# A change to a kernel

A Trainium2 kernel in raw Bass. Each change is traced through the code before it is run; then its result is given, and at the end why.

## The inputs

The reference program's inputs, by name, type and shape:

~~~text
x: float32 [32, 128, 128]
ctx_1024: float32 [32, 128, 128]
L0_attn_W_q: float32 [128, 128]
L0_attn_W_k: float32 [128, 128]
L0_attn_W_v: float32 [128, 128]
L0_attn_W_o: float32 [128, 128]
L0_attn_W_down_kv: float32 [128, 32]
L0_attn_W_up_k: float32 [32, 128]
L0_attn_W_up_v: float32 [32, 128]
L0_xattn_Wv: float32 [128, 128]
L0_xattn_bv: float32 [128]
L0_xattn_Wo: float32 [128, 128]
L0_xattn_bo: float32 [128]
L0_ffn_ln_g: float32 [128]
L0_ffn_ln_b: float32 [128]
L0_ffn_router_w: float32 [128, 8]
L0_ffn_eg: float32 [8, 128]
L0_ffn_eb: float32 [8, 128]
L0_ffn_W1: float32 [8, 128, 512]
L0_ffn_b1: float32 [8, 512]
L0_ffn_W2: float32 [8, 128, 512]
L0_ffn_b2: float32 [8, 512]
L0_ffn_Wo: float32 [8, 512, 128]
L0_ffn_bo: float32 [8, 128]
~~~

## The kernel

This version passes the check below. Parts that the changes do not touch are left out, as marked.

~~~python
import math
from contextlib import ExitStack
import concourse.bass as bass
from concourse import mybir
F32 = mybir.dt.float32
I32 = mybir.dt.int32
U32 = mybir.dt.uint32
ALU = mybir.AluOpType
ACT = mybir.ActivationFunctionType
AX = mybir.AxisListType
P = 128
EPS = 1e-5
LAMBDA = 0.01
NEG = -3.0e38
def decoder_layer(nc, x, ctx_in, W_q, W_k, W_v, W_o, W_down, W_upk, W_upv, xWv, xbv, xWo, xbo,
                  ln_g, ln_b, router, eg, eb, W1, b1, W2, b2, Wo, bo, out):
    B, S, D = x.shape
# ... lines 18 to 23 left out
    CH = HID // P
# ... lines 25 to 45 left out
    with ExitStack() as es:
        def sb(name, shape, dt=F32):
            return es.enter_context(nc.sbuf_tensor(name, shape, dt))
        def sem(name):
            return es.enter_context(nc.semaphore(name))
        xall = sb("xall", [P, B, D])
# ... lines 52 to 56 left out
        ident = sb("ident", [P, P])
        ones = sb("ones", [P, P])
        earlier = sb("earlier", [P, P]); first = sb("first", [P, P])
# ... lines 60 to 69 left out
        mhalf = sb("mhalf", [P, 4])
        eps_col = sb("eps_col", [P, 4])
# ... lines 72 to 107 left out
        both = sb("both", [P, E])
# ... lines 109 to 114 left out
        ps_s = es.enter_context(nc.psum_tensor("ps_s", [P, 2, 4, S], F32))
        ps_t = es.enter_context(nc.psum_tensor("ps_t", [P, 2, 512], F32))
        ps_a = es.enter_context(nc.psum_tensor("ps_a", [P, 512], F32))
        ps_m = es.enter_context(nc.psum_tensor("ps_m", [P, 3, 4, P], F32))
        heads_bank = [ps_s[:, 0], ps_s[:, 1]] + [ps_t[:, k, :].rearrange("p (j s) -> p j s", j=4) for k in range(2)]
        mix_v, mix_s = ps_a[:, 0:S], ps_a[:, S:2 * S]
        m0a, m0b, m0c = ps_m[:, 0, 0, :], ps_m[:, 0, 1, :], ps_m[:, 0, 2, :]
        m1a, m1b = ps_m[:, 1, 0, :], ps_m[:, 1, 1, :]
        m2a, m2b, m2c, m2d = ps_m[:, 2, 0, :], ps_m[:, 2, 1, :], ps_m[:, 2, 2, 0:E], ps_m[:, 2, 2, E:2 * E]
        m2e, late_o = ps_m[:, 2, 2, 2 * E:3 * E], ps_m[:, 2, 3, :]
# ... lines 125 to 142 left out
        ginv = sem("ginv"); gA_ready = sem("gA_ready")
        o_done = sem("o_done"); oT_ready = sem("oT_ready"); x_out = sem("x_out")
        stat2 = sem("stat2"); mean2 = sem("mean2"); eps2 = sem("eps2"); nm_ready = sem("nm_ready"); nm1_ready = sem("nm1_ready"); gained = sem("gained"); scaled = sem("scaled"); rstd2 = sem("rstd2"); x2_ready = sem("x2_ready")
        xc_ready = sem("xc_ready"); xf_ready = sem("xf_ready")
        stat4 = sem("stat4"); mean4 = sem("mean4"); eps4 = sem("eps4"); rstd4 = sem("rstd4"); xhat_ready = sem("xhat_ready")
        f_trans = sem("f_trans"); fT_ready = sem("fT_ready"); routed = sem("routed")
        top_ready = sem("top_ready"); logits_read = sem("logits_read"); oh_ready = sem("oh_ready")
        both_ready = sem("both_ready"); ranked = sem("ranked"); cum_ready = sem("cum_ready"); chosen = sem("chosen")
        rank_read = sem("rank_read"); row_ready = sem("row_ready")
        line_ends = sem("line_ends"); eps5 = sem("eps5"); picked = sem("picked")
        def before(eng, s, v):
            if v > 0:
                eng.wait_ge(s, v)
        def experts(rows, b):
            return rows[:, b, D + 1:D + 1 + E].bitcast(U32)
        def ever(b):
            return 0 <= b < B
        def upto(eng, s, b):
            before(eng, s, min(b, B - 1) + 1)
        first_step = -2
        AT_ONCE = 3
        def spreads(b):
            return len(range(AT_ONCE + (b - AT_ONCE) % 2, b, 2))
        euler = sb("euler", [P, B // 4]); gate1 = sb("gate1", [P, B]); gate2 = sb("gate2", [P, B])
        cnt = sb("cnt", [P, E]); need = sb("need", [P, E, 2 * MAXT])
        ntiles = sb("ntiles", [P, E]); used = sb("used", [P, E]); tile_end = sb("tile_end", [P, E]); base = sb("base", [P, E])
        lowest = sb("lowest", [P, E])
        halved = sb("halved", [P, 2, E]); over = sb("over", [P, E]); row0 = sb("row0", [P, E])
        fbase = sb("fbase", [P, E + 1]); hbase = sb("hbase", [P, E + 1])
        line = sb("line", [P, 2, 2, E + 2]); rise = sb("rise", [P, 2, 2, E + 1])
        begun = sb("begun", [P, TILES, E + 1]); work = sb("work", [1, 2, TILES, E + 1])
        ecol = sb("ecol", [P, TILES]); texp = sb("texp", [1, TILES], I32)
        srow_f = sb("srow_f", [1, 2, TILES]); srow = sb("srow", [1, TILES], I32)
        rt = sem("rt"); rt_gap = sem("rt_gap"); rt_exp = sem("rt_exp"); rt_cnt = sem("rt_cnt"); rt_tab = sem("rt_tab")
        w1t = sb("w1t", [P, 2, HID]); w2t = sb("w2t", [P, 2, HID]); wot = sb("wot", [P, 2, CH, D])
        xst = sb("xst", [P, 2, 2, RW])
        mine = sb("mine", [P, 2]); dest = sb("dest", [P, TILES, 2], U32)
        prt = sb("prt", [P, 3, PRM]); bot = sb("bot", [P, 3, D])
        xg = sb("xg", [P, 2, TILE])
        x2c = sb("x2c", [P, CH, TILE]); sil = sb("sil", [P, CH, TILE]); hid = sb("hid", [P, 2, CH, TILE])
        yt = sb("yt", [P, 2, 2, D])
        w_in = [sem("w_in0"), sem("w_in1")]; wo_in = [sem("wo_in0"), sem("wo_in1")]; s_in = [sem("s_in0"), sem("s_in1")]
        p_in = sem("p_in"); b_in = sem("b_in"); s_trans = sem("s_trans"); xg_ready = sem("xg_ready")
        up = sem("up"); biased = sem("biased"); clipped = sem("clipped"); silued = sem("silued")
# ... lines 187 to 193 stand in the diff
        gates_ready = sem("gates_ready"); spread = sem("spread"); summed = sem("summed")
        stat5 = sem("stat5"); mean5 = sem("mean5"); rstd5 = sem("rstd5")
        nm5_ready = sem("nm5_ready"); fin_ready = sem("fin_ready")
        diag = [call[:, :, :], xhat[:, :, 0:D]]
        def last_bank(k):
            if k in (2, 3):
                return ps_t[:, k - 2, :].rearrange("p (a d) -> p a d", d=D)
            if k == 4:
                return ps_a[:, :].rearrange("p (a d) -> p a d", d=D)
            return ps_s[:, k, :, :] if k < 2 else ps_m[:, k - 5, :, :]
        def sum_bank(t):
            return last_bank(t % 8)[:, t // 8, :]
        MIXED = 8
        banks = [ps_s[:, 0], ps_s[:, 1]] + [ps_t[:, k, :].rearrange("p (a b) -> p a b", a=4) for k in (1, 0)]
        ps_x2 = [t[:, 0:2, :].rearrange("p a b -> p (a b)") for t in banks]
        ps_x1 = [t[:, 2:4, :].rearrange("p a b -> p (a b)") for t in banks]
        def ps_y(n):
            return ps_m[:, 1 if n < MIXED else n % 2, 0:2, :].rearrange("p a b -> p (a b)")
        def ps_x(n):
            return ps_t[:, 0, 0:TILE] if n == 0 else ps_a[:, 0:TILE]
        def tiles(step, first, last):
            for i in range(first, last + 1):
                step(i, i % 2)
        def outs(n):
            return 16 * sum(kind[:max(n, 0)])
        def has(i, lag):
            return 0 <= i - lag < TILES
        with nc.Block() as block:
            @block.sync
            def _(sp):
                sp.dma_start(setup[:, 0, :], W_k).then_inc(ld_kv, 16)
                sp.dma_start(setup[:, 1, :], W_v).then_inc(ld_kv, 16)
                sp.dma_start(setup[:, 4, 0:DL], W_down).then_inc(ld_k, 16)
                sp.dma_start(setup[0:DL, 5, :], W_upk).then_inc(ld_k, 16)
                sp.dma_start(xall[:, 0:1, :], x[0:1].rearrange("b s d -> s b d")).then_inc(ld_x0, 16)
                sp.dma_start(wq[:, :], W_q).then_inc(ld_q, 16)
                sp.dma_start(xall[:, 1:4, :], x[1:4].rearrange("b s d -> s b d")).then_inc(ld_x[0], 16)
                for j in range(GH):
                    sp.dma_start(wo[32 * j:32 * j + 32, :],
                                  W_o.rearrange("(r j d) n -> j r d n", r=GRP, j=GH)[j]).then_inc(ld_wo, 16)
                sp.dma_start(bv_col[:, :], xbv.rearrange("(p a) -> p a", a=1)).then_inc(ld_p, 16)
                sp.dma_start(bo_row[:, :], xbo.rearrange("(a n) -> a n", a=1).to_broadcast([P, D])).then_inc(ld_p, 16)
                sp.dma_start(gain_row[:, :], ln_g.rearrange("(a n) -> a n", a=1).to_broadcast([P, D])).then_inc(ld_p, 16)
                sp.dma_start(offset_row[:, :], ln_b.rearrange("(a n) -> a n", a=1).to_broadcast([P, D])).then_inc(ld_p, 16)
                sp.dma_start(router_w[:, :], router).then_inc(ld_p, 16)
                def spread_keys(b):
                    img = kimg[b % 2]
                    sp.wait_ge(k_ready, b + 1)
                    before(sp, k_spread[b % 2], 16 * spreads(b))
                    sp.dma_start(bass.AP(img.tensor, img.offset, [[KIMG_H, H], [GH * S, HD], [1, S]]),
                                 kT[:, b % 3, :]).then_inc(k_stored, 16)
                    sp.wait_ge(k_stored, 16 * (b + 1 - AT_ONCE))
                    before(sp, scored, b - 2)
                    sp.dma_start(kbd[:, b % 3, :, :].rearrange("p j s -> p (j s)"),
                                 bass.AP(img.tensor, img.offset, [[GH * KIMG_H, P // 32], [GH * S, 32], [1, GH * S]])
                                 ).then_inc(k_spread[b % 2], 16)
                def rows_of_none():
                    sp.wait_ge(rcst, 19)
                    for e in range(E):
# ... lines 253 to 267 left out
                for b in range(B):
# ... lines 269 to 280 left out
                    if b % 4 == 2 and b + 2 < B:
                        n = b + 2
                        sp.dma_start(xall[:, n:n + 4, :], x[n:n + 4].rearrange("b s d -> s b d")).then_inc(ld_x[n // 4 % 2], 16)
# ... lines 284 to 318 left out
                for i, (t, n) in enumerate(LOADS):
# ... lines 320 to 322 left out
                for t in range(0, B, 2):
                    sp.wait_ge(fin_ready, t + 2)
                    sp.dma_start(out[t:t + 2].rearrange("b s d -> s b d"), xall[:, t:t + 2, :]).then_inc(stored, 16)
                sp.wait_ge(stored, 16 * B // 2)
            @block.gpsimd
            def _(pool):
                pool.memset(ident[:, :], 0.0).then_inc(cst, 1)
                pool.wait_ge(cst, 1)
                pool.affine_select(out=ident[:, :], in_=ident[:, :], compare_op=ALU.not_equal, fill=1.0,
# ... lines 332 to 340 left out
                pool.memset(mhalf[:, :], -0.5).then_inc(cst, 1)
                pool.memset(eps_col[:, :], EPS).then_inc(cst, 1)
                pool.memset(shift2[:, 0:1], EPS).then_inc(cst, 1)
                pool.memset(shift2[:, 1:2], EPS * EPS / (1.0 + EPS)).then_inc(cst, 1)
# ... lines 345 to 394 left out
                def rstd1_of(b):
                    pool.wait_ge(mean1, b + 1)
                    before(pool, x1_ready, b)
                    pool.tensor_tensor(rs1[:, :], mv1[:, 1:2], eps_col[:, 0:1], ALU.add).then_inc(eps1, 1)
                    pool.wait_ge(eps1, b + 1)
                    pool.tensor_tensor(rs1[:, :], rs1[:, :], mhalf[:, 0:1], ALU.pow).then_inc(rstd1, 1)
                def rstd2_of(b):
# ... lines 402 to 406 left out
                    pool.tensor_tensor(rs2[:, :], rs2[:, :], mhalf[:, 0:2], ALU.pow).then_inc(rstd2, 1)
                def rstd4_of(b):
                    pool.wait_ge(mean4, b + 1)
                    before(pool, xhat_ready, b)
                    pool.tensor_tensor(rs4[:, :], mv4[:, 1:2], eps_col[:, 0:1], ALU.add).then_inc(eps4, 1)
                    pool.wait_ge(eps4, b + 1)
                    pool.tensor_tensor(rs4[:, :], rs4[:, :], mhalf[:, 0:1], ALU.pow).then_inc(rstd4, 1)
# ... lines 414 to 448 left out
                def gate_powers(k):
                    if k == 0:
                        pool.wait_ge(rt_gap, 1)
                    some = slice(k * B // 4, (k + 1) * B // 4)
                    pool.tensor_tensor(gate2[:, some], euler[:, :], gate1[:, some], ALU.pow).then_inc(rt_exp, 1)
# ... lines 454 to 481 left out
                    beside(i, 1)
                    if has(i, 2):
                        n = i - 2
                        pool.wait_ge(y_ready, n + 1)
                        pool.wait_ge(aimed, n + 1)
                        if n < TILES - 1:
                            before(pool, y_out, outs(n))
                        for a in range(kind[n]):
                            pool.indirect_dma_start(ys_dram[:, :], bass.IndirectOffsetOnAxis(ap=dest[:, n, a:a + 1], axis=0),
                                                    yt[:, par, a, :], None).then_inc(y_out, 16)
                    beside(i, 2)
                def beside(i, place_):
                    if (i, place_) == (0, 1): rstd4_of(B - 4); choices(B - 5)
                    if (i, place_) == (0, 2): scatter(B - 6)
                    if (i, place_) == (1, 1): rstd1_of(B - 1)
                    if (i, place_) == (1, 2): rstd4_of(B - 3); biased_sum(B - 1)
                    if (i, place_) == (2, 0): rstd2_of(B - 2)
                    if (i, place_) == (2, 2): router_rows(B - 2); scatter(B - 5)
                    if (i, place_) == (3, 2): choices(B - 4)
                    if (i, place_) == (4, 2): rstd4_of(B - 2)
                    if (i, place_) == (5, 0): rstd2_of(B - 1)
                    if (i, place_) == (5, 1): router_rows(B - 1)
                    if (i, place_) == (5, 2): scatter(B - 4); choices(B - 3)
                    if (i, place_) == (6, 1): rstd4_of(B - 1)
                    if (i, place_) == (7, 1): choices(B - 2)
                    if (i, place_) == (7, 2): scatter(B - 3)
                    if (i, place_) == (8, 1): choices(B - 1)
                    if (i, place_) == (8, 2): scatter(B - 2)
                    if (i, place_) == (9, 0): total()
                    if (i, place_) == (9, 2): scatter(B - 1)
                    if (i, place_) == (10, 1): gate_powers(0)
                    if (i, place_) == (10, 2): gate_powers(1)
                    if (i, place_) == (11, 1): gate_powers(2)
                    if (i, place_) == (11, 2): gate_powers(3)
                for s in range(first_step, B + 1):
                    if 0 <= s + 2 < AT_ONCE: blocks_of_keys(s + 2)
                    if s == B: expert_step(-1)
                    if ever(s - 3): rstd2_of(s - 3)
                    if ever(s): shift(s)
                    if ever(s - 7): scatter(s - 7)
                    if ever(s - 5) and s < B: choices(s - 5)
                    if ever(s - 2): biased_sum(s - 2)
                    if ever(s - 3): router_rows(s - 3)
                    if ever(s - 1) and s < B: rstd1_of(s - 1)
                    if ever(s - 4) and s < B: rstd4_of(s - 4)
# ... lines 527 to 536 stand in the diff
                    pe.wait_ge(ld_w, 16 * 3)
                    pe.matmul(m2a, setup[0:DL, 0, :], setup[0:DL, 6, :], start=True, stop=True).then_inc(su_p, 1)
                    pe.transpose(m2b, setup[:, 2, :], ident[:, :]).then_inc(su_p, 1)
                    pe.transpose(ps_m[:, 2, 2, :], setup[:, 3, :], ident[:, :]).then_inc(su_p, 1)
                def trans_f(s):
                    b = s - 6
                    upto(pe, x1_ready, s - 3)
                    pe.wait_ge(xf_ready, b + 1)
                    pe.transpose(m0c, xf[:, b % 2, :], ident[:, :]).then_inc(f_trans, 1)
                def trans_c(s):
                    b = s - 3
                    upto(pe, x1_ready, s - 3)
                    pe.wait_ge(ld_c[b // 4 % 2], 16 * (b // 8 + 1))
                    pe.transpose(m0b, call[:, b, :], ident[:, :]).then_inc(c_trans, 1)
                def trans_x(s):
                    b = s + 2
                    upto(pe, x1_ready, s - 3)
                    if b == 0:
                        pe.wait_ge(ld_x0, 16)
                    else:
                        pe.wait_ge(ld_x[b // 4 % 2], 16 * (b // 8 + 1))
                    pe.transpose(m0a, xall[:, b, :], ident[:, :]).then_inc(x_trans, 1)
                def vp(s):
                    b = s - 3
                    upto(pe, xT_ready, s + 2)
                    upto(pe, fT_ready, s - 6)
                    pe.wait_ge(cT_ready, b + 1)
                    pe.matmul(m0b, xwvT[:, :], cT[:, :], start=True, stop=True).then_inc(vp_done, 1)
                def project(s):
                    b = s - 2
                    pe.wait_ge(attT_ready, b + 1)
                    upto(pe, xT_ready, s + 2)
                    upto(pe, cT_ready, s - 3)
                    upto(pe, fT_ready, s - 6)
                    upto(pe, vpT_ready, s - 3)
                    if b == 0:
                        pe.wait_ge(ld_wo, 16 * GH)
                    pe.matmul(m0a, attT[:, :], wo[:, :], start=True, stop=False)
                    pe.matmul(m0a, ident[:, :], xall[:, b, :], start=False, stop=True).then_inc(projected, 1)
                def queries(s):
                    b = s + 2
                    pe.wait_ge(xT_ready, b + 1)
                    upto(pe, v_ready, s - 1)
                    upto(pe, oT_ready, s - 4)
# ... lines 581 to 635 left out
                def second_sum(s):
# ... lines 637 to 642 left out
                    pe.matmul(m2a, ident[:, :], x1b[:, :], start=False, stop=True).then_inc(x_out, 1)
                def scores(b):
# ... lines 645 to 649 left out
                    for i in range(GRP):
# ... lines 651 to 653 left out
                        rows = slice(32 * i, 32 * i + 32)
                        mm = pe.matmul(heads_bank[i], qT[rows, b % 3, :], kbd[rows, b % 3, :, :], start=True, stop=True)
                    mm.then_inc(scored, 1)
                def trans_p(b, i):
                    pe.wait_ge((exped0, exped1)[i // 2], b + 1)
                    upto(pe, decayq[i], b + 1)
                    for j in range(4):
                        mm = pe.transpose(heads_bank[i][:, j, :], sc[:, 2 * (b % 2) + i // 2, 4 * (i % 2) + j, :], ident[:, :])
# ... lines 662 to 697 left out
                def p_down(i, c, par):
# ... lines 699 to 711 left out
                    for a in range(kind[i]):
                        mm = pe.matmul(ps_y(i)[:, a * P:(a + 1) * P], hid[:, par, c, a * P:(a + 1) * P], wot[:, par, c, :],
                                       start=(c == 0 and a == 0), stop=(c == CH - 1), skip_group_check=True)
                    mm.then_inc(down, 1)
                def rows(n):
# ... lines 717 to 724 left out
                    for a in range(kind[n]):
                        mm = pe.transpose(ps_x(n)[:, a * P:(a + 1) * P], xst[:, par, a, 0:D], ident[:, :])
                    mm.then_inc(s_trans, 1)
                def beside(i, c):
                    if (i, c) == (0, 0): trans_f(B + 1); trans_c(B + 1)
                    if (i, c) == (0, 1): gram_of(B + 1); logits(B + 1); vp(B + 1)
                    if (i, c) == (0, 3): project(B + 1)
                    if (i, c) == (1, 1): second_out(B + 1)
                    if (i, c) == (1, 3): ranks(B + 1); second_sum(B + 1)
                    if (i, c) == (2, 0): trans_f(B + 2); trans_c(B + 2)
                    if (i, c) == (2, 1): vp(B + 2)
                    if (i, c) == (3, 0): gram_of(B + 2); logits(B + 2)
                    if (i, c) == (4, 0): second_out(B + 2)
                    if (i, c) == (4, 2): ranks(B + 2); second_sum(B + 2)
                    if (i, c) == (5, 0): trans_f(B + 3)
                    if (i, c) == (5, 2): logits(B + 3)
                    if (i, c) == (6, 0): trans_f(B + 4)
                    if (i, c) == (6, 1): ranks(B + 3)
                    if (i, c) == (6, 3): logits(B + 4)
                    if (i, c) == (7, 0): trans_f(B + 5)
                    if (i, c) == (7, 2): ranks(B + 4)
                    if (i, c) == (8, 0): logits(B + 5)
                    if (i, c) == (8, 3): ranks(B + 5)
                    if (i, c) == (9, 2): all_counts()
                def expert_step(i):
                    par = i % 2
                    for c in range(CH):
                        if has(i, 0):
                            p_up(i, c, par)
                        if has(i, 1) and not (c == 0 and i < MIXED):
                            if c == 1 and i < MIXED:
                                p_down(i - 1, 0, 1 - par)
                            p_down(i - 1, c, 1 - par)
                        if c == 1 and has(i, -1):
                            rows(i + 1)
                        beside(i, c)
                pe.wait_ge(cst, 2)
                pe.wait_ge(su_v, 1)
                pe.transpose(ps_s[:, 0, 0, :], setup[:, 0, :], ident[:, :]).then_inc(su_p, 1)
                pe.wait_ge(su_a, 1)
                pe.wait_ge(ld_k, 16 * 2)
                pe.matmul(ps_s[0:DL, 0, 0, :], setup[:, 4, 0:DL], setup[:, 1, :], start=True, stop=True).then_inc(su_p, 1)
                trans_x(first_step)
                pe.wait_ge(su_a, 2)
                pe.matmul(m1a, setup[0:DL, 0, :], setup[0:DL, 5, :], start=True, stop=True).then_inc(su_p, 1)
                pe.wait_ge(su_a, 3)
                for s in range(first_step, B + 1):
                    if ever(s): scores(s)
# ... lines 773 to 779 stand in the diff
                    if ever(s - 3): vp(s)
                    if ever(s + 2): queries(s)
                    if ever(s - 1): trans_p(s - 1, 0)
                    if ever(s - 2): project(s)
                    if ever(s - 1): trans_p(s - 1, 1)
                    if ever(s): values(s)
                    if ever(s - 1): trans_p(s - 1, 2)
                    if ever(s - 3): second_out(s)
                    if ever(s - 1): trans_p(s - 1, 3)
                    if ever(s - 6): ranks(s)
                    if ever(s - 3): second_sum(s)
                    if ever(s - 1): mix(s - 1, 0)
                    if ever(s - 1): mix(s - 1, 1)
                    if ever(s - 1): mix(s - 1, 2)
                    if s == B: rows(0)
                    if ever(s - 1): mix(s - 1, 3)
                    if ever(s - 1): mix_sums(s - 1)
                for i in range(TILES + 1):
                    expert_step(i)
                assert (TILES - 1) % 2 == 0
                pe.wait_ge(y_sum, TILES - 1)
                for k in (4, 7, 6, 0, 1, 2, 3, 5):
                    if k == 5:
                        pe.wait_ge(y_sum, TILES)
                    pe.matmul(last_bank(k), ident[:, :], xall[:, k:B:8, :], start=True, stop=False, skip_group_check=True)
                pe.wait_ge(spread, 1)
# ... lines 806 to 812 stand in the diff
            @block.scalar
            def _(act):
                def copy(out, in_):
                    return act.activation(out, in_, ACT.Copy)
                act.wait_ge(zeroed, 1)
                copy(gex[:, 0:1], zrow[:, 0:1])
# ... lines 819 to 827 stand in the diff
                    copy(xwoT[:, :], ps_m[:, 2, 2, :]).then_inc(su_a, 1)
                def group0(s):
                    upto(act, f_trans, s - 6)
                    upto(act, c_trans, s - 3)
                    upto(act, x_trans, s + 2)
                def copy_x(b):
                    group0(b - 2)
                    before(act, v_done, b - 2)
                    copy(xT[:, b % 3, :], m0a).then_inc(xT_ready, 1)
                def copy_c(b):
                    group0(b + 3)
                    before(act, vp_done, b)
                    copy(cT[:, :], m0b).then_inc(cT_ready, 1)
                def copy_f(b):
                    group0(b + 6)
                    before(act, routed, b)
                    copy(xfT[:, :], m0c).then_inc(fT_ready, 1)
                def copy_vp(b):
                    act.wait_ge(vp_done, b + 1)
                    before(act, o_done, b)
                    if b == 0:
                        act.wait_ge(ld_p, 16 * 5)
                    act.activation(vpT[:, :], m0b, ACT.Identity, bias=bv_col[:, 0:1]).then_inc(vpT_ready, 1)
                def copy_q(b):
                    act.wait_ge(q_done, b + 1)
                    act.wait_ge(k_done, b + 1)
                    before(act, scored, b - 2)
                    copy(qT[:, b % 3, :], m1a).then_inc(q_ready, 1)
                def copy_k(b):
                    act.wait_ge(q_done, b + 1)
                    act.wait_ge(k_done, b + 1)
                    if 3 <= b < AT_ONCE + 3:
                        act.wait_ge(k_made, b - 2)
                    before(act, k_stored, 16 * (b - 2 - AT_ONCE))
                    copy(kT[:, b % 3, :], m1b).then_inc(k_ready, 1)
                def copy_v(b):
                    act.wait_ge(v_done, b + 1)
                    upto(act, o_done, b - 3)
                    before(act, mixed, b - 1)
                    rows = vpad[:, b % 2, :].rearrange("p (r w) -> p r w", r=GRP)[:, :, 0:GH * 32]
                    copy(rows.rearrange("p r (j c) -> p r j c", j=GH)[:, :, :, 0:HD],
                         m1a.rearrange("p (r j d) -> p r j d", r=GRP, j=GH)).then_inc(v_ready, 1)
                def copy_o(b):
                    act.wait_ge(o_done, b + 1)
# ... lines 872 to 874 left out
                def exp_heads(b):
                    slot = 2 * (b % 2)
                    act.wait_ge(maxed0, b + 1)
                    for h in range(HALF):
                        done = act.activation(sc[:, slot, h, :], sc[:, slot, h, :], ACT.Exp, bias=rowmax[:, slot, h:h + 1])
# ... lines 880 to 884 left out
                def second_weights(b):
                    act.wait_ge(ginv, b + 1)
                    before(act, o_done, b)
                    act.activation(gA[:, :], gex[:, :], ACT.Copy, scale=gsum[:, 0:1]).then_inc(gA_ready, 1)
                def norm1(b):
# ... lines 890 to 893 left out
                    act.activation(x1[:, b % 2, :], m0a, ACT.Identity, bias=nm1[:, 0:1], scale=rs1[:, 0:1]).then_inc(x1_ready, 1)
                def norm4(b):
                    act.wait_ge(xf_ready, b + 1)
                    act.wait_ge(nm_ready, b + 1)
                    act.activation(xhat[:, b, 0:D], xf[:, b % 2, :], ACT.Identity, bias=nm4[:, 0:1],
                                   scale=rs4[:, 0:1]).then_inc(xhat_ready, 1)
# ... lines 900 to 903 left out
                def gram_exp(b):
                    act.wait_ge(gmax_ready, b + 1)
                    before(act, gA_ready, b)
                    act.activation(gex[:, :], gm[:, :], ACT.Exp, bias=gmax[:, 0:1], accum_out=gsum[:, 0:1]).then_inc(gexp, 1)
                def diagonals(k):
# ... lines 909 to 913 left out
                    for m in range(3 * k, min(3 * k + 3, 2 * B)):
                        done = act.activation(diag[m % 2][:, m // 2, :], ident[:, :], ACT.Copy,
                                              scale=(gate1, gate2)[m % 2][:, m // 2:m // 2 + 1])
                        if m == 2 * B - 1:
                            done.then_inc(spread, 1)
                def bias(i, c, par):
# ... lines 920 to 923 left out
                    act.activation(x2c[:, c, 0:w], ps_x2[c][:, 0:w], ACT.Identity,
                                   bias=prt[:, i % 3, 2 + CH + c:3 + CH + c]).then_inc(biased, 1)
# ... lines 926 to 945 left out
                    if (i, place) == (6, 2): norm4(B - 2)
                    if (i, place) == (7, 1): copy_f(B - 1)
                    if (i, place) == (8, 1): norm4(B - 1)
                def expert_step(i):
                    par = i % 2
                    if has(i, 0):
                        act.wait_ge(p_in, i + 1)
                        bias(i, 0, par)
                    if has(i, 1):
                        silu(i - 1, 1)
                    beside(i, 1)
                    if has(i, 0):
                        bias(i, 1, par)
                        if i >= FULL:
                            diagonals(i - FULL)
                        beside(i, 2)
                        bias(i, 2, par)
                        silu(i, 0)
                        beside(i, 3)
                        bias(i, 3, par)
                        beside(i, 4)
                act.wait_ge(su_p, 1)
                copy(setup[:, 1, :], ps_s[:, 0, 0, :]).then_inc(su_a, 1)
                act.wait_ge(su_p, 2)
                copy(setup[0:DL, 0, :], ps_s[0:DL, 0, 0, :]).then_inc(su_a, 1)
                copy_x(0)
                act.wait_ge(su_p, 3)
                copy(wkf[:, :], m1a).then_inc(su_a, 1)
                for s in range(first_step, B + 2):
                    if ever(s + 1) and s > -1: copy_x(s + 1)
                    if ever(s - 2): exp_half(s - 2)
                    if ever(s - 4): copy_vp(s - 4)
                    if ever(s + 1): copy_k(s + 1)
                    if ever(s + 1): copy_q(s + 1)
                    if ever(s - 4): gram_exp(s - 4)
                    if ever(s - 2): copy_p(s - 2, 0)
                    if ever(s - 4): second_weights(s - 4)
                    if ever(s - 7): norm4(s - 7)
                    if ever(s - 2): copy_p(s - 2, 1)
                    if ever(s - 4): copy_o(s - 4)
                    if ever(s - 2): copy_p(s - 2, 2)
                    if ever(s - 2): copy_p(s - 2, 3)
                    if ever(s - 1): copy_v(s - 1)
                    if ever(s - 3): norm1(s - 3)
# ... lines 990 to 1003 stand in the diff
                dve.wait_ge(ld_kv, 16 * 2)
                dve.tensor_tensor(setup[:, 0, :], setup[:, 0, :], setup[:, 1, :], ALU.add).then_inc(su_v, 1)
                dve.wait_ge(cst, 3)
                dve.tensor_copy(gm[:, :], setup[:, 7, :].bitcast(I32)).then_inc(su_v, 1)
                dve.memset(vpad[:, :, :], 0.0)
                dve.memset(pick[:, :], 0.0).then_inc(su_v, 1)
                dve.wait_ge(su_v, 3)
                dve.memset(pick[:, :].rearrange("p (r w) -> p r w", r=GRP)[:, :, 0:HD], 1.0).then_inc(picked, 1)
                dve.scalar_tensor_tensor(out=setup[:, 7, :], in0=gm[:, :], scalar=-1.0, in1=gm[:, :],
                                         op0=ALU.mult, op1=ALU.max).then_inc(su_v, 1)
                dve.wait_ge(su_a, 4)
                dve.tensor_scalar(decay[:, :], decay[:, :], SCALE, None, ALU.mult).then_inc(su_v, 1)
                dve.wait_ge(su_v, 5)
                dve.wait_ge(cst, 10)
                def decayed_scores(b, i):
                    dve.wait_ge(scored, b + 1)
                    before(dve, p_trans[i], b - 1)
                    j = 4 * (i % 2)
                    dve.tensor_tensor(sc[:, 2 * (b % 2) + i // 2, j:j + 4, :], heads_bank[i],
                                      decay[:, :].unsqueeze(1).to_broadcast([P, 4, S]), ALU.mult).then_inc(decayq[i], 1)
                def row_max(b, half):
                    slot = 2 * (b % 2) + half
                    dve.wait_ge(decayq[2 * half], b + 1)
                    dve.wait_ge(decayq[2 * half + 1], b + 1)
                    if half == 0:
                        before(dve, exped0, b - 1)
                    else:
                        before(dve, shifted, b - 1)
                    dve.tensor_reduce(rowmax[:, slot, :], sc[:, slot], AX.X, ALU.max,
                                      negate=True).then_inc((maxed0, maxed1)[half], 1)
                def sums(b):
                    dve.wait_ge(mixed, b + 1)
                    before(dve, attT_ready, b)
                    dve.reciprocal(rinv[:, :], mix_s).then_inc(sums_inv, 1)
                def heads(b):
                    dve.wait_ge(sums_inv, b + 1)
                    before(dve, projected, b)
                    dve.tensor_tensor(attT[:, :], mix_v, rinv[:, :], ALU.mult).then_inc(attT_ready, 1)
                def stats1(b):
                    dve.wait_ge(projected, b + 1)
                    before(dve, mean1, b)
                    dve.bn_stats(st1[:, :], m0a).then_inc(stat1, 1)
                def aggr1(b):
                    dve.wait_ge(stat1, b + 1)
# ... lines 1048 to 1079 left out
                def centred(b):
                    dve.wait_ge(mean2, b + 1)
                    if b == 0:
                        dve.wait_ge(ld_p, 16 * 5)
                        dve.tensor_scalar(gain_row[:, :], gain_row[:, :], (1.0 + EPS) ** -0.5, None, ALU.mult).then_inc(gained, 1)
# ... lines 1085 to 1088 left out
                def norm2(b):
                    dve.wait_ge(rstd2, b + 1)
                    dve.tensor_scalar(xall[:, b, :], m2a, mv2[:, 0:1], rs2[:, 0:1],
# ... lines 1092 to 1128 left out
                def row_of(b):
                    dve.wait_ge(rank_read, b + 1)
                    with nc.allow_low_precision(reason="row numbers: whole, and all but one of the summed are zero"):
# ... lines 1132 to 1214 left out
                def late_steps():
                    link(dve.tensor_tensor(rise[:, :, :, :], line[:, :, :, 1:E + 2], line[:, :, :, 0:E + 1], ALU.subtract))
                    for k, some in ((0, slice(0, LATE)), (1, slice(LATE, REST))):
# ... lines 1218 to 1237 left out
                def clip(i, h):
                    dve.wait_ge(biased, CH * i + 2 * h + 2)
                    two = x2c[:, 2 * h:2 * h + 2, 0:P * kind[i]]
                    dve.tensor_scalar(two, two, 20.0, -20.0,
# ... lines 1242 to 1315 left out
                    if has(i, 0):
                        clip(i, 0)
                    if has(i, -1):
                        take_rows(i + 1)
                    beside(i, 3)
                    if has(i, 0):
                        gate(i, 0, par)
                    beside(i, 4)
                    if has(i, 0):
                        clip(i, 1)
                    beside(i, 5)
                for s in range(first_step, B):
                    if ever(s - 2): gram_max(s - 2)
                    if ever(s + 1): decayed_scores(s + 1, 2)
                    if ever(s - 5): best_index(s - 5)
                    if ever(s - 2): gram_inv(s - 2)
                    if ever(s - 5): one_hot(s - 5)
                    if ever(s + 1): decayed_scores(s + 1, 3)
                    if ever(s - 1): stats1(s - 1)
                    if ever(s - 4): stats4(s - 4)
                    if ever(s - 1): aggr1(s - 1)
                    if ever(s + 1): row_max(s + 1, 0)
                    if ever(s - 4): aggr4(s - 4)
                    if ever(s - 6): row_of(s - 6)
                    if s - 5 == EARLY: early_counts()
                    if ever(s - 5): own_rank(s - 5)
                    if ever(s - 2): stats2(s - 2)
                    if ever(s - 2): aggr2(s - 2)
                    if ever(s - 1): shift1(s - 1)
                    if ever(s + 1): row_max(s + 1, 1)
                    if ever(s - 2): centred(s - 2)
                    if s == B - 1: take_rows(0)
                    if ever(s): sums(s)
                    if ever(s - 2): norm2(s - 2)
                    if ever(s + 2): decayed_scores(s + 2, 0)
                    if ever(s - 4): shift4(s - 4)
                    if ever(s): heads(s)
                    if s - 5 == EARLY: early_tiles()
                    if s - 6 == EARLY: early_experts(); early_steps()
                    if s - 7 == EARLY: early_rows()
                    if ever(s - 1) and s < B - 1: masked_gram(s - 1)
                    if ever(s + 2): decayed_scores(s + 2, 1)
                    if ever(s - 4) and s < B - 1: best(s - 4)
                for i in range(TILES + 2):
                    expert_step(i)
                    if i == 12: gates()
                def last_stats(t):
                    dve.wait_ge(summed, t + 1)
                    dve.bn_stats(st5[:, t, :], sum_bank(t)).then_inc(stat5, 1)
# ... lines 1365 to 1384 stand in the diff
        'L0_ffn_W2', 'L0_ffn_b2', 'L0_ffn_Wo', 'L0_ffn_bo']
_OUTS = [((32, 128, 128), 'float32')]
def kernel(**inputs):
    import numpy as _np
    import concourse.bacc as _bacc
    from concourse import mybir as _mybir
    from concourse.bass_utils import run_bass_kernel_spmd as _run
    nc = _bacc.Bacc("TRN2", target_bir_lowering=False, num_devices=1)
    arrays, args = {}, []
    for name in _INS:
        a = _np.ascontiguousarray(inputs[name])
        arrays[f"in_{name}_dram"] = a
        args.append(nc.dram_tensor(f"in_{name}_dram", a.shape, _mybir.dt.from_np(a.dtype), kind="ExternalInput").ap())
    for i, (shape, dtype) in enumerate(_OUTS):
        dt = _mybir.dt.from_np(_np.dtype(dtype))
        args.append(nc.dram_tensor(f"out_{i}_dram", shape, dt, kind="ExternalOutput").ap())
    decoder_layer(nc, *args)
    r = _run(nc, [arrays], core_ids=[0])
    got = tuple(r.results[0][f"out_{i}_dram"] for i in range(len(_OUTS)))
    return got[0]
~~~

## The check

Each version is built for the chip and then run in the instruction-level simulator with its race detector on. The run must end, and the outputs must be finite and agree with the reference within bounds. A version can fail by a data race, a semaphore race, a deadlock, NaN or inf, wrong values, a read of memory that it has not written, or a refusal by the build. The simulator fills memory that was never written with NaN and refuses most reads of bytes that still belong to an earlier tile.

## Change 1, to the kernel above

~~~diff
--- before.py
+++ after.py
@@ -187,7 +187,7 @@
         gated = sem("gated"); hid_ready = sem("hid_ready"); down = sem("down"); y_sum = sem("y_sum")
         y_ready = sem("y_ready"); y_out = sem("y_out")
         own = sem("own"); aimed = sem("aimed")
-        LOADS = [(0, 2), (2, 2)] + [(t, 4) for t in range(4, B, 4)]
+        LOADS = [(0, 2), (2, 2)] + [(t, 4) for t in range(4, B - 4, 4)] + [(B - 4, 2), (B - 2, 2)]
         g12 = sb("g12", [P, 2, B, D])
         st5 = sb("st5", [P, B, 6]); mv5 = sb("mv5", [P, B, 2]); rs5 = sb("rs5", [P, B]); nm5 = sb("nm5", [P, B])
         got = [sem(f"got{i}") for i in range(len(LOADS))]; stored = sem("stored")
@@ -527,10 +527,11 @@
                 for i in range(TILES + 2):
                     expert_step(i)
                 pool.wait_ge(y_out, outs(TILES))
-                for u in range(B // 2):
-                    two = slice(2 * u, 2 * u + 2)
+                for u, (t, n) in enumerate(LOADS):
+                    pool.wait_ge(mean5, t + n)
+                    pool.tensor_tensor(rs5[:, t:t + n], mv5[:, t:t + n, 1], eps_col[:, 0:n], ALU.add).then_inc(eps5, 1)
                     pool.wait_ge(eps5, u + 1)
-                    pool.tensor_tensor(rs5[:, two], rs5[:, two], mhalf[:, 0:2], ALU.pow).then_inc(rstd5, 1)
+                    pool.tensor_tensor(rs5[:, t:t + n], rs5[:, t:t + n], mhalf[:, 0:n], ALU.pow).then_inc(rstd5, 1)
             @block.tensor
             def _(pe):
                 def other_weights():
@@ -773,7 +774,7 @@
                     if ever(s - 6): trans_f(s)
                     if ever(s - 3): trans_c(s)
                     if ever(s + 2) and s > first_step: trans_x(s)
-                    if s == -1: other_weights()
+                    if s == 0: other_weights()
                     if ever(s - 3): gram_of(s)
                     if ever(s - 6): logits(s)
                     if ever(s + 2): keys(s)
@@ -806,7 +807,6 @@
                 for i, (t0, n) in enumerate(LOADS):
                     pe.wait_ge(got[i], 16)
                     for t in range(t0, t0 + n):
-                        before(pe, fin_ready, t - 7)
                         pe.matmul(sum_bank(t), diag[0][:, t, :], g12[:, 0, t, :], start=False, stop=False, skip_group_check=True)
                         pe.matmul(sum_bank(t), diag[1][:, t, :], g12[:, 1, t, :], start=False, stop=True,
                                   skip_group_check=True).then_inc(summed, 1)
@@ -819,9 +819,10 @@
                 act.dma_start(setup[0:DL, 6, :], W_upv).then_inc(ld_w, 16)
                 act.dma_start(setup[:, 2, :], xWv).then_inc(ld_w, 16)
                 act.dma_start(setup[:, 3, :], xWo).then_inc(ld_w, 16)
-                def other_weights():
+                def decay_of():
                     act.wait_ge(su_v, 4)
                     act.activation(decay[:, :], setup[:, 7, :], ACT.Exp, scale=-LAMBDA).then_inc(su_a, 1)
+                def other_weights():
                     act.wait_ge(su_p, 6)
                     copy(wvf[:, :], m2a).then_inc(su_a, 1)
                     copy(xwvT[:, :], m2b).then_inc(su_a, 1)
@@ -990,14 +991,16 @@
                     if ever(s - 1): exp_heads(s - 1)
                     if ever(s - 6) and s <= B: copy_f(s - 6)
                     if ever(s - 3) and s <= B: copy_c(s - 3)
-                    if s == -1: other_weights()
+                    if s == -1: decay_of()
+                    if s == 0: other_weights()
                 for i in range(TILES + 1):
                     expert_step(i)
-                for t in range(B):
-                    act.wait_ge(nm5_ready, t // 2 + 1)
-                    act.wait_ge(summed, t + 1)
-                    act.activation(xall[:, t, :], sum_bank(t), ACT.Identity, bias=nm5[:, t:t + 1],
-                                   scale=rs5[:, t:t + 1]).then_inc(fin_ready, 1)
+                for u, (t0, n) in enumerate(LOADS):
+                    act.wait_ge(nm5_ready, u + 1)
+                    for t in range(t0, t0 + n):
+                        act.wait_ge(summed, t + 1)
+                        act.activation(xall[:, t, :], sum_bank(t), ACT.Identity, bias=nm5[:, t:t + 1],
+                                       scale=rs5[:, t:t + 1]).then_inc(fin_ready, 1)
             @block.vector
             def _(dve):
                 dve.memset(zrow[:, :], 0.0).then_inc(zeroed, 1)
@@ -1365,20 +1368,16 @@
                 def last_aggr(t):
                     dve.wait_ge(stat5, t + 1)
                     dve.bn_aggr(mv5[:, t, :], st5[:, t, :]).then_inc(mean5, 1)
-                def last_eps(u):
-                    two = slice(2 * u, 2 * u + 2)
-                    dve.wait_ge(mean5, 2 * u + 2)
-                    dve.tensor_scalar(rs5[:, two], mv5[:, two, 1], EPS, None, ALU.add).then_inc(eps5, 1)
                 def last_shift(u):
-                    two = slice(2 * u, 2 * u + 2)
+                    t, n = LOADS[u]
                     dve.wait_ge(rstd5, u + 1)
-                    dve.scalar_tensor_tensor(out=nm5[:, two], in0=mv5[:, two, 0], scalar=-1.0, in1=rs5[:, two],
+                    dve.scalar_tensor_tensor(out=nm5[:, t:t + n], in0=mv5[:, t:t + n, 0], scalar=-1.0, in1=rs5[:, t:t + n],
                                              op0=ALU.mult, op1=ALU.mult).then_inc(nm5_ready, 1)
-                for t in range(B + 4):
+                for t in range(B + 2):
                     if ever(t): last_stats(t)
                     if ever(t - 1): last_aggr(t - 1)
-                    if t % 2 == 0 and ever(t - 2): last_eps((t - 2) // 2)
-                    if t % 2 == 1 and ever(t - 4): last_shift((t - 4) // 2)
+                    for u, (t0, n) in enumerate(LOADS):
+                        if t0 + n + 1 == t: last_shift(u)
 _INS = ['x', 'ctx_1024', 'L0_attn_W_q', 'L0_attn_W_k', 'L0_attn_W_v', 'L0_attn_W_o', 'L0_attn_W_down_kv',
         'L0_attn_W_up_k', 'L0_attn_W_up_v', 'L0_xattn_Wv', 'L0_xattn_bv', 'L0_xattn_Wo', 'L0_xattn_bo',
         'L0_ffn_ln_g', 'L0_ffn_ln_b', 'L0_ffn_router_w', 'L0_ffn_eg', 'L0_ffn_eb', 'L0_ffn_W1', 'L0_ffn_b1',
~~~

### Trace

**Step 1. The hunks.**
- `LOADS`: the tail `(28,4)` becomes `(28,2),(30,2)`. `got` is sized from it.
- Pool tail: adds the EPS add for each load into `rs5` (waits `mean5`, increments `eps5`), then a pow over n columns. Reads `eps_col` and `mhalf`.
- PE: `other_weights` moves from s=-1 to s=0. It writes `ps_m` bank 2.
- PE tail: `before(pe, fin_ready, t - 7)` is removed. Touches the `sum_bank` banks.
- ACT: `decay_of` is split off (`su_v`, `su_a`). It stays at s=-1, and `other_weights` goes to the end of s=0.
- ACT tail: grouped by load, waits `nm5_ready` u+1.
- DVE tail: `last_eps` is gone, `last_shift(u)` takes n columns, and the loop runs to B+2.

**Step 2. Load list.** `out` has B = 32. The new list is (0,2),(2,2),(4,4),(8,4),...,(24,4),(28,2),(30,2): 2 + 6 + 2 = 10 entries, against 9 before, covering 0..31 once. `got` gains one semaphore. The total of semaphores cannot be formed from the printed lines, but one `rt_*`-sized addition is small. The SP loads iterate the same list; their wait, ahead of the loop (in left-out lines 284-318), is left out.

**Step 3. Pool tail operands.** n is 2 or 4. `eps_col` and `mhalf` are [P,4] and are memset whole, so columns 0:4 are written. `mv5[:, t:t+n, 1]` is [P,n] in SBUF, and so is `rs5`. GpSimd touches no PSUM here. `mean5` reaches t+n once `last_aggr(t+n-1)` has finished, so u=0 waits 2, u=2 waits 8, u=9 waits 32. The pow waits `eps5` u+1, with one increment per u. The add of u+1 touches other columns than the pow of u. Operands and order hold.

**Step 4. DVE tail, are all shifts reached?** `last_shift(u)` runs at t = t0+n+1: u=0 at 3, u=1 at 5, u=2 at 9, u=3 at 13, u=8 at 31, u=9 at 33. `range(B + 2)` ends at 33, so all ten run. It waits `rstd5` u+1, which covers `rs5`. `mv5` columns up to t0+n-1 are ordered because `rstd5` follows the Pool wait on `mean5`. ACT waits `nm5_ready` u+1 and reads columns t0..t0+n-1 only. The removed `last_eps` took a wait on `mean5`; Pool now has it.

**Step 5. Can the tail deadlock?** Shift 2 sits behind `last_stats(9)`, which needs `summed` 10. PE needs only `got[3]` for tiles 8 and 9, with no `fin_ready` wait any more. ACT for tiles 4..7 follows shift 2. No cycle arises. SP waits `fin_ready` t+2, which ends at 32, the number of ACT increments.

**Step 6. Weights setup.** `su_a` is raised only by ACT: 1, 2 and 3 before the loop, 4 by `decay_of`, 5 to 7 by the copies of `wvf`, `xwvT`, `xwoT`. DVE's `wait_ge(su_a, 4)` therefore still means decay. `decay_of` waits `su_v` 4, which DVE raises before its own `su_a` wait. No circle there.

**Step 7. Does moving the copies leave a reader early?** PE at s=0 issues `scores(0)`, `trans_x(0)`, `other_weights`, keys, `queries(0)`, `values(0)`. `queries(0)` waits `xT_ready` 3, raised by `copy_x(2)` in ACT's s=1, which is issued after ACT's s=0 `other_weights`. ACT's queue is strict FIFO, though issue order alone is not a completion proof. The `su_a` wait of `values` stands in left-out lines, so this is not judged further. ACT at s=0 needs `x_trans` 2 and `q_done`/`k_done` 2, from PE's s=-1, then `su_p` 6 from PE's s=0 before `queries(0)`. PE's `scores(0)` needs q and k from ACT's s=-1. No printed circle. Bank 2 of `ps_m` has no other printed user before s=3.

**Step 8. What did `fin_ready` t-7 guard?** `sum_bank(t)` is `last_bank(t % 8)[:, t // 8, :]`. Tile 0 is columns 0:128 of `ps_s` bank 0 and tile 8 is columns 128:256 of the same 2 KiB bank, all 128 partitions. The old line at t=8 waited `fin_ready` 1: ACT's read of tile 0 done, and through `nm5_ready` and `stat5` the DVE read as well. Addresses differ, but the bank and quadrants are the same. The Trainium skill's PSUM page says that a TensorE write and a ScalarE or VectorE access to one bank × quadrant at once collide, even at disjoint columns, and asks for guarding by bank.

**Step 9. Does another line order them?** PE before tile 8 waits only `got[3]` = 16, a DMA into `g12` slots 8..11. `g12` is [P,2,B,D], one slot per tile, so no reuse forces its load to follow ACT. `summed` is raised by PE, not waited on. Tile 0 on ACT waits for stats(0..1), aggr, Pool add, Pool pow, shift 0 (after `last_stats(3)`). Nothing ties that chain to PE's tile 8. Middle: tiles 4..7 cannot be read by ACT until `last_stats(9)` is past, so ACT reads tile 4 (bank 4, `ps_a`) while PE may run to tile 12 in the same `ps_a`. Last: tile 31 against 23, bank 7. The two reader engines also lose their order: DVE `bn_stats` of tile 12 against ACT's read of tile 4, both in `ps_a`.

**Step 10. Is the bank rule kept elsewhere?** `copy_q` waits both `q_done` and `k_done` though it reads only `m1a`; `project` waits `fT_ready` and `cT_ready` though it writes only `m0a`; `group0` does the same for bank 0. The extra ones among those waits are purely about banks, as the removed one was.

**Step 11. Weighing.** Renaming, ranges, counts and weights close on printed lines, except the `su_a` wait of `values`, which is unseen. The fault found is the unordered PE write against ACT and DVE reads in one PSUM bank, first possible at tile 8. Values would stay right by address, so the only expected form is a bank conflict. What remains open is the unseen waits of the SP loads and whether overlap of disjoint columns is reported. The forecast is a data race of the bank-conflict kind.

Verdict before the run: it fails with a data race (chance of passing: 32 in 100).

### Result

The version failed with a data race.

~~~text
PsumBankConflict: PSUM bank conflict (core 0): PE WRITE(ps_s) and the earlier DVE READ(ps_s) both use PSUM bank 0, partitions 0-31, and nothing orders them: the earlier instruction is DVE instruction #1437 and engine PE is only synchronized with DVE instructions through #1436.
Prior Instruction I-17482 : DVE BNStats wait:S[summed]>=1 out=[dt.float32@st5_set:[[192, 128], [1, 6]]] in=[dt.float32@ps_s_set:[[1024, 128], [1, 128]]]  update:S[stat5]++1
Current Instruction I-10467 :  PE Matmult wait:S[got3]>=16 out=[dt.float32@ps_s_set+128:[[1024, 128], [1, 128]]] in=[dt.float32@g12_set+1024:[[8192, 128], [1, 128]], dt.float32@call_set+1024:[[4096, 128], [1, 128]]] start_tensor_calc=False stop_tensor_calc=False tile_size=(128, 128) tile_position=(0, 0) 
~~~

## Trying a fix

Steps 8 and 9 found this. PE's matmul at `ps_s+128`, with `got3` and `g12+1024`, is tile 8; DVE #1437, waiting `summed` 1, is `last_stats(0)`. Removing `before(pe, fin_ready, t - 7)` unordered them. Restoring it covers DVE through ACT, for every bank.

~~~diff
--- before.py
+++ after.py
@@ -808,4 +808,5 @@
                     pe.wait_ge(got[i], 16)
                     for t in range(t0, t0 + n):
+                        before(pe, fin_ready, t - 7)
                         pe.matmul(sum_bank(t), diag[0][:, t, :], g12[:, 0, t, :], start=False, stop=False, skip_group_check=True)
                         pe.matmul(sum_bank(t), diag[1][:, t, :], g12[:, 1, t, :], start=False, stop=True,
~~~

Tile t again follows ACT's read of tile t-8, which follows DVE's statistics. The new grouping adds a deadlock risk, but the waits close: the shift of a four-tile load at t0 needs tile t0+5, which needs ACT on tile t0-3, released by the shift at t0+1. The last loads need tile 31 and ACT on tile 23, already released. What remains is a fault hidden earlier, chiefly in left-out load waits, so passing is likely. Chance of passing: 90 in 100.

The patched version passed the check.

The run confirms that the patched version builds, ends and orders the bank's users; it was not run on a chip. The patch cures the fault. It gives up the removal of the wait, so PE can no longer run ahead of ACT by more than eight tiles; the other hunks stay. The forecast's "released by the shift at t0+1" is false for t0 = 4: tile 9 needs tile 1, whose shift runs at 3, not 5.

## Why change 1 failed

The rule is the PSUM page's: two engines must not use one bank × quadrant at once, even at disjoint columns. Before the change the `fin_ready` wait protected both readers: ACT raises it after its own read, and ACT's `nm5_ready` wait follows the DVE statistics. By that page an actual overlap on the chip raises `PSUM_COLLISION` and can corrupt reads; whether these accesses overlap in time is not run.

The trace in hindsight. The forecast was right. Steps 8 and 9 decided it, and both hold: the first named what `fin_ready` t-7 had guarded, the second that only `got[3]` remained. The result settles the doubt in step 11 whether disjoint columns are reported, and shows for this pair that the unseen waits of the SP loads give no order. Step 7 left the `su_a` wait of `values` open; the patched version keeps that move and passes. Step 9's later pair, DVE on tile 12 against ACT on tile 4 in `ps_a`, is not in the message; in the patched version PE's tile 12 waits for `fin_ready` 5, so ACT's read of tile 4 comes first. Step 5 found no cycle with the wait gone, and the passing run shows none with it back.

To carry over. When a wait between PE and the readers of PSUM is removed, list which tiles share a bank and a quadrant, not which share columns, and find another wait that orders PE's next write there after every earlier DVE and ACT read there.
